# A change to a kernel

A Trainium2 kernel in raw Bass. Each change is traced through the code before it is run; then its result is given, and at the end why.

## The inputs

From the reference program:

~~~python
kernel_name = 'mk_vit_tower_d2_tok_img1024_r4_e45bf7'
~~~

The reference program's inputs, by name, type and shape:

~~~text
x: float32 [32, 3, 96, 96]
L0_tok_W_lin: float32 [256, 768]
L0_tok_b_lin: float32 [256]
L0_tok_class_token: float32 [1, 1, 256]
L0_tok_position_embeddings: float32 [1, 37, 256]
L0_attn_wq: float32 [16, 64, 256]
L0_attn_wk: float32 [16, 64, 256]
L0_attn_wv: float32 [16, 64, 256]
L0_attn_wo: float32 [256, 1024]
L0_ffn_w1: float32 [256, 1024]
L0_ffn_b1: float32 [1024]
L0_ffn_w2: float32 [1024, 256]
L0_ffn_b2: float32 [256]
L1_attn_Wq: float32 [256, 1024]
L1_attn_Wk: float32 [256, 1024]
L1_attn_Wv: float32 [256, 1024]
L1_attn_Wo: float32 [1024, 256]
L1_attn_bo: float32 [256]
L1_ffn_gate_weight: float32 [8, 256]
L1_ffn_w1: float32 [8, 1024, 256]
L1_ffn_b1: float32 [8, 1024]
L1_ffn_w2: float32 [8, 256, 1024]
L1_ffn_b2: float32 [8, 256]
~~~

## The kernel

This version passes the check below. Parts that the changes do not touch are left out, as marked.

~~~python
from contextlib import ExitStack
import concourse.bass as bass
from concourse import mybir
F32 = mybir.dt.float32
F32R = mybir.dt.float32r
BF16 = mybir.dt.bfloat16
I32 = mybir.dt.int32
ALU = mybir.AluOpType
ACT = mybir.ActivationFunctionType
AX_X = mybir.AxisListType.X
P = 128
B, C, IMG, PATCH = 32, 3, 96, 16
SIDE = IMG // PATCH
TOK = SIDE * SIDE + 1
D = 256
KD = D // P
KF = C * PATCH * PATCH // P
HEADS, DH = 16, 64
HD = HEADS * DH
KO = HD // P
FF = 1024
KH = FF // P
E = 8
TOPK = 4 * 256 * 6
NLOG = B * TOK * E
GI = 3
GW = GI * TOK + 1
MASK_ROWS = TOK + GI
NG = -(-B // GI)
NTOK = [min(GI, B - g * GI) * TOK for g in range(NG)]
T = (NG - 1) * GW + NTOK[-1]
GC = 3
CW = GC * GW
NC = -(-NG // GC)
CHUNKS = [(c * CW, min(CW, T - c * CW)) for c in range(NC)]
MW = 2 * -(-T // (2 * NC))
MCHUNKS = [(c * MW, min(MW, T - c * MW)) for c in range(NC)]
GROUPS = [list(range(c * GC, min((c + 1) * GC, NG))) for c in range(NC)]
QH = 4
NQ = HEADS // QH
QUADS = [(c, g, t) for c in range(NC) for g in GROUPS[c] for t in range(NQ)]
NU = NQ // 2
PAIRS = [(c, g, u) for c in range(NC) for g in GROUPS[c] for u in range(NU)]
TAIL = 2
EPS = 1e-5
UNIT = 256.0
MAGIC = 1.5 * 2.0 ** 23
KNOT = 64.0
MAGIC_KNOT = MAGIC * KNOT
BL = 32
BIG = 3.4028234663852886e38
S_POS = 0
S_CLS = S_POS + KD * TOK
S_BLIN = S_CLS + KD
S_BO = S_BLIN + KD
# ... lines 56 to 59 left out
S_GATE = S_B2M + KD * E
S_END = S_GATE + KD * E
SPLITS = 4
NP = KH * NC // 2
PIECE = KD * 1024
WSLOTS = 4
def vit_tower(nc, x, w_lin, weights, small, ident_in, mask_in, b1_in, out):
    with ExitStack() as ctx:
        def sb(name, shape, dt=F32):
            return ctx.enter_context(nc.sbuf_tensor(name, shape, dt))
        def sem(name):
            return ctx.enter_context(nc.semaphore(name))
        h = sb("h", [P, KD, T])
        xn = sb("xn", [P, 2, KD, T], F32R)
        wslot = sb("wslot", [P, WSLOTS, 2, PIECE], F32R)
        raw = sb("raw", [P, 2, PIECE])
        hid = sb("hid", [P, 2, 2, KH * CW], F32R)
        work = sb("work", [P, HEADS, CW])
        vbuf = sb("vbuf", [P, 2, HD])
        probs = sb("probs", [P, 4, QH * GW])
        probsT = sb("probsT", [P, 2, QH * GW])
        xc = sb("xc", [P, KD, CW])
        sq = sb("sq", [P, KD, CW])
        rs = sb("rs", [P, CW])
        rt = sb("rt", [P, CW])
        prm = sb("prm", [P, S_END])
        addT = sb("addT", [P, KD, TOK])
        b1r = sb("b1r", [BL + 1, FF], F32R)
        ones_r = sb("ones_r", [BL + 1, CW], F32R)
        b2u = sb("b2u", [P, KD])
        gateR = sb("gateR", [P, 2, KD * E], F32R)
        ident = sb("ident", [P, P])
# ... lines 92 to 95 left out
        c_magic = sb("c_magic", [P, 2])
        c_knot0 = sb("c_knot0", [P, 1])
        c_knot1 = sb("c_knot1", [P, 1])
# ... lines 99 to 111 left out
        bank = {n: ctx.enter_context(nc.psum_tensor(n, [P, 512], F32))
                for n in ("D0", "D1", "S0", "S1", "T0", "T1", "O0", "O1")}
        BD = [bank["D0"], bank["D1"]]
        BS = [bank["S0"], bank["S1"]]
        BT = [bank["T0"], bank["T1"]]
        BO = [bank["O0"], bank["O1"]]
        BH = BD + BS
        BSCORE = BS + [BO[1]]
        small_in = sem("small_in")
        mats_in = sem("mats_in")
        raw_in = [sem("raw_in0"), sem("raw_in1")]
        patch_in = [sem(f"patch_in{n}") for n in range(NC - 1)]
        high_ready = sem("high_ready")
        start_split = sem("start_split")
        pool_split = sem("pool_split")
        dve_line = sem("dve_line")
        pool_part = sem("pool_part")
        consts = sem("consts")
# ... lines 130 to 157 left out
        h_attn = [sem(f"h_attn{n}") for n in range(2)]
        ff1_mm = sem("ff1_mm")
        ff_t = sem("ff_t")
        ff_abs = sem("ff_abs")
        ff_knot = sem("ff_knot")
        ff_y0 = sem("ff_y0")
        ff_y1 = sem("ff_y1")
        ff_dy = sem("ff_dy")
        ff_frac = sem("ff_frac")
        ff_lin = sem("ff_lin")
        y0_gated = sem("y0_gated")
        ff_q = sem("ff_q")
        ff_pos = sem("ff_pos")
        ff_z = sem("ff_z")
        ff_hi = sem("ff_hi")
        ff_hid = sem("ff_hid")
        ff2_mm = sem("ff2_mm")
        ff2_ev = sem("ff2_ev")
# ... lines 176 to 190 left out
        FIRST_W = 1 + NC
        NSTART = FIRST_W + 1
        NPIECE = FIRST_W + len(weights)
        def piece_split(i):
            return (start_split, i + 1) if i < NSTART else (pool_split, i - NSTART + 1)
        def piece_place(i):
            if i == 0:
                return [wslot[:, WSLOTS - 1, k, 0:KF * D] for k in range(2)]
            if i < FIRST_W:
                c = i - 1
                return [hid[:, c % 2, k, 0:KF * CHUNKS[c][1]] for k in range(2)]
            return [wslot[:, (i - FIRST_W) % WSLOTS, k, :] for k in range(2)]
        def piece_raw(i):
            if 2 <= i <= 3:
                n = KF * CW
                return work[:, :, :].rearrange("p m n -> p (m n)")[:, (i - 2) * n:(i - 2) * n + piece_size(i)]
            if i == 4:
                return vbuf[:, :, :].rearrange("p s n -> p (s n)")[:, 0:piece_size(i)]
            return raw[:, (i if i < 2 else i - 3) % 2, 0:piece_size(i)]
        def landed(eng, i):
            if 2 <= i <= 4:
                eng.wait_ge(patch_in[i - 2], 16)
            else:
                k = i if i < 2 else i - 3
                eng.wait_ge(raw_in[k % 2], 16 * (k // 2 + 1))
        def piece_size(i):
            return KF * D if i == 0 else KF * CHUNKS[i - 1][1] if i < FIRST_W else PIECE
        def place_free(i):
            if i < FIRST_W:
                return (emb_mm, KD * (i - 2)) if i >= 3 else None
            j = i - FIRST_W
            if j < WSLOTS - 1:
                return None
            return [(emb_mm, KD * NC),
                    (qk_mm[0], 16 * (NC - 1) + 8), (qk_mm[0], 16 * NC), (v_mm[0], 2 * NG), (out_mm[0], KD * NC),
                    (ff1_mm, KH * NC), (ff2_mm, KD * NC),
                    (qk_mm[1], 16 * (NC - 1) + 8), (qk_mm[1], 16 * NC), (v_mm[1], 2 * NG), (out_mm[1], KD * NC),
                    ][j - 3] if j < 14 else ((m1_mm, m2_mm)[j % 2], (KH, KD)[j % 2] * NC * ((j - 14) // 2 + 1))
        W_QKVO = [0, 6]
        W_FF, W_MOE = 4, 10
        def weight(j, k, width):
            return wslot[:, j % WSLOTS, k, :].rearrange("p (a n) -> p a n", n=width)
        def wait_weight(eng, j):
            eng.wait_ge(*piece_split(FIRST_W + j))
        def heads(t):
            return [2 * QH * (t // 2) + t % 2 + 2 * i for i in range(QH)]
        def cols(g):
            return slice(g * GW, g * GW + NTOK[g])
        def ff_bufs(p):
            w = CHUNKS[2 * p // KH][1]
            if p % 3 < 2:
                four = [work[:, 8 * (p % 3) + 2 * k:8 * (p % 3) + 2 * k + 2, :] for k in range(4)]
            else:
                flat = vbuf[:, :, :].rearrange("p s n -> p (s n)")
                four = [t.rearrange("p (i n) -> p i n", i=2) for t in
                        [flat[:, 2 * k * CW:2 * (k + 1) * CW] for k in range(3)]
                        + [probs[:, :, :].rearrange("p s n -> p (s n)")[:, 0:2 * CW]]]
            return [t[:, :, 0:w] for t in four]
        def ff_rows(p, k):
            c, m = 2 * p // KH, 2 * p % KH
            return hid[:, c % 2, k, :].rearrange("p (m n) -> p m n", n=CW)[:, m:m + 2, 0:CHUNKS[c][1]]
        def moe_add(pool, e, c, dc):
            a, w = MCHUNKS[c]
            j = (e * NC + c) * KD + dc
            pool.wait_ge(m_y, j + 1)
            if j >= KD * NC:
                pool.wait_ge(h_moe, j - KD * NC + 1)
            nc.gpsimd.tensor_tensor(h[:, dc, a:a + w], h[:, dc, a:a + w], moe_y(j)[:, 0:w],
                                    ALU.add).then_inc(h_moe, 1)
        def moe_first(pool, j):
            c, dc = j // KD, j % KD
            a, w = MCHUNKS[c]
            pool.wait_ge(gb_act, c + 1)
            pool.wait_ge(m_y, j + 1)
            y = moe_y0(j)[:, 0:w]
            nc.gpsimd.tensor_tensor(y, y, moe_gate(0, c)[:, 0:w], ALU.mult).then_inc(y0_gated, 1)
            pool.wait_ge(y0_gated, j + 1)
            nc.gpsimd.tensor_tensor(h[:, dc, a:a + w], h[:, dc, a:a + w], y, ALU.add).then_inc(h_moe, 1)
        def moe_y0(j):
            return vbuf[:, j // 3, j % 3 * CW:(j % 3 + 1) * CW] if j < 6 else probs[:, j - 6, 0:CW]
        def moe_g(s):
            return work[:, s % 4, :]
        def moe_y(j):
            return work[:, 4 + j % 4, :]
        def moe_gate(e, c):
            return work[:, 8 + (e % 2) * NC + c, :]
        def heads_out(k, c, u, a, nt):
            m = QH * u
            return hid[:, c % 2, k, :].rearrange("p (m n) -> p m n", n=CW)[:, m:m + QH, a:a + nt]
        def out_pair(nt):
            return BO[0][:, 0:QH * GW].rearrange("p (m n) -> p m n", n=GW)[:, :, 0:nt]
        def pairs(c):
            mine = [u for u in range(len(PAIRS)) if PAIRS[u][0] == c]
            n = 2 * KO // TAIL
            steps = [(u, ()) for u in mine]
            for k in range(TAIL):
                steps.append((mine[-1] + 1 + k, range(k * n, (k + 1) * n) if c + 1 < NC else ()))
            return mine, steps
        def score_bank(q):
            return BSCORE[q % 3]
        def qk_sides(l, c):
            if c == 0:
                sides = [(2 * l, i) for i in range(2 - l, NC)]
                return {5 * k: v for k, v in enumerate(sides)}, {5 * k + 4: v for k, v in enumerate(sides)}
            if c == 1:
                return {}, {}
            return {2 * KO - 4: (2 * l + 1, c - 2)}, {2 * KO - 1: (2 * l + 1, c - 2)}
        block = ctx.enter_context(nc.Block())
        @block.sync
        def _(sp):
            for i in range(NPIECE):
                if i == FIRST_W or i == FIRST_W + 1:
                    sp.wait_ge(*piece_split(i - FIRST_W))
                elif i > FIRST_W + 1:
                    sp.wait_ge(*piece_split(i - 2))
                if i == 0:
                    src = w_lin
                elif i < FIRST_W:
                    a, w = CHUNKS[i - 1]
                    src = x[:, :, a:a + w]
                else:
                    src = weights[i - FIRST_W]
                dst = piece_raw(i)
                if 0 < i < FIRST_W:
                    dst = dst.rearrange("p (k n) -> p k n", k=KF)
                sp.dma_start(dst, src).then_inc(patch_in[i - 2] if 2 <= i <= 4 else raw_in[(i if i < 2 else i - 3) % 2], 16)
                if i == 1:
                    sp.dma_start(prm[:, :], small).then_inc(small_in, 16)
                    sp.dma_start(ident[:, :], ident_in).then_inc(mats_in, 16)
                    sp.dma_start(maskf, mask_in).then_inc(mats_in, 16)
                    sp.dma_start(b1row[0:1, :], b1_in).then_inc(mats_in, 16)
                    sp.dma_start(b1row[BL:BL + 1, :], b1_in).then_inc(mats_in, 16)
            for c, (a, w) in enumerate(MCHUNKS):
                sp.wait_ge(h_moe, KD * NC * (E - 1) + KD * (c + 1))
                sp.dma_start(out[:, :, a:a + w], h[:, :, a:a + w]).then_inc(stored, 16)
            sp.wait_ge(stored, 16 * NC)
        @block.gpsimd
        def _(pool):
            nc.gpsimd.memset(mean_w[:, :], 1.0 / D).then_inc(consts, 1)
            nc.gpsimd.memset(c_eps[:, :], EPS).then_inc(consts, 1)
            nc.gpsimd.memset(ones_r[:, :].bitcast(F32), 1.0).then_inc(consts, 1)
            nc.gpsimd.memset(b1r[:, :].bitcast(F32), 0.0).then_inc(consts, 1)
            for k, value in enumerate((MAGIC, -MAGIC)):
                nc.gpsimd.memset(c_magic[:, k:k + 1], value).then_inc(consts, 1)
            nc.gpsimd.memset(c_knot0[:, :], MAGIC_KNOT / UNIT).then_inc(consts, 1)
            nc.gpsimd.memset(c_knot1[:, :], (MAGIC_KNOT - KNOT) / UNIT).then_inc(consts, 1)
            def split(i):
                pool.wait_ge(high_ready, i + 1)
                high, low = piece_place(i)
                nc.gpsimd.tensor_tensor(low, piece_raw(i), high.bitcast(F32), ALU.subtract).then_inc(pool_split, 1)
            def split_part(i, k):
                pool.wait_ge(high_ready, i + 1)
                high, low = piece_place(i)
                sl = slice(k * PIECE // SPLITS, (k + 1) * PIECE // SPLITS)
                nc.gpsimd.tensor_tensor(low[:, sl], piece_raw(i)[:, sl], high.bitcast(F32)[:, sl],
                                        ALU.subtract).then_inc(pool_split if k == SPLITS - 1 else pool_part, 1)
            def normalise(l):
                for q in range(len(QUADS)):
                    c, g, t = QUADS[q]
                    nt, k = NTOK[g], QH * (q % 4)
                    pr = probs[0:nt, q % 4, :].rearrange("p (h n) -> p h n", h=QH)[:, :, 0:nt]
                    rb = rsum[0:nt, k:k + QH].rearrange("p (h n) -> p h n", n=1).to_broadcast([nt, QH, nt])
                    pool.wait_ge(s_inv[l], q + 1)
                    nc.gpsimd.tensor_tensor(pr, pr, rb, ALU.mult).then_inc(p_norm[l], 1)
                    k = q - (len(QUADS) - 2 * SPLITS)
                    if k >= 0:
                        split_part(FIRST_W + W_QKVO[l] + 4 + k // SPLITS, k % SPLITS)
            for i in range(NSTART, FIRST_W + W_FF):
                split(i)
            normalise(0)
            for p in range(NP):
                if KH // 2 < p <= 3 * KH // 2:
                    k = p - KH // 2 - 1
                    split_part(FIRST_W + W_FF + 2 + k // SPLITS, k % SPLITS)
            for i in range(FIRST_W + W_MOE - 2, FIRST_W + W_MOE):
                split(i)
            normalise(1)
            for i in range(FIRST_W + W_MOE + 2, FIRST_W + W_MOE + 4):
                split(i)
            for e in range(1, E):
                for c in range(NC):
                    if c == 0 and e + 1 < E:
                        for i in (2, 3):
                            split(FIRST_W + W_MOE + 2 * e + i)
                    if e == 1 and c == 0:
                        for j in range(KD * NC):
                            moe_first(pool, j)
                    for dc in range(KD):
                        moe_add(pool, e, c, dc)
        def split_products(pe, psum, w, xs, n, last_sem, between=None, first=True):
            k = 0
            for i in range(n):
                (wh, wl), (xh, xl) = w(i), xs(i)
                for a, b in ((wh, xh), (wh, xl), (wl, xh)):
                    mm = pe.matmul(psum, a, b, start=(first and k == 0), stop=(k == 3 * n - 1))
                    k += 1
                if between is not None and i == n // 2 - 1:
                    between()
            mm.then_inc(last_sem, 1)
        @block.tensor
        def _(pe):
            def hidden(slot, kk, a, w):
                return [hid[:, slot, k, kk * CW + a:kk * CW + a + w] for k in range(2)]
            def normed(kk, sl):
                return [xn[:, k, kk, sl] for k in range(2)]
# ... lines 396 to 406 left out
            NORMED = [h_set, h_attn[0], h_ff, h_attn[1]]
            def mean(n, c):
                a, w = CHUNKS[c]
                pe.wait_ge(NORMED[n], KD * (c + 1))
                if c >= 1:
                    pe.wait_ge(ln_xc[n], c)
                for k in range(KD):
                    mm = pe.matmul(BT[0][:, 0:w], mean_w[:, :], h[:, k, a:a + w],
                                   start=(k == 0), stop=(k == KD - 1))
                mm.then_inc(ln_mean[n], 1)
            def variance(n, c):
                a, w = CHUNKS[c]
                pe.wait_ge(ln_sq[n], c + 1)
                if c >= 1:
                    pe.wait_ge(ln_out[n], c)
                for k in range(KD):
                    mm = pe.matmul(BT[1][:, 0:w], mean_w[:, :], sq[:, k, 0:w],
                                   start=(k == 0), stop=(k == KD - 1))
                mm.then_inc(ln_var[n], 1)
# ... lines 426 to 570 left out
            def ff_up(c):
                a, w = CHUNKS[c]
                pe.wait_ge(ln_out[1], c + 1)
                if c == 0:
                    wait_weight(pe, W_FF)
                for m in range(KH):
                    s = KH * c + m
                    if s >= 4:
                        pe.wait_ge(ff_t, s - 3)
                    elif s < 2:
                        pe.wait_ge(h_attn[0], KD * (NC - 1) + s + 1)
                    if s == 0:
                        pe.wait_ge(b1_ready, 3)
                    pe.matmul(BH[s % 4][:, 0:w], b1r[:, m * P:(m + 1) * P], ones_r[:, 0:w], start=True, stop=False)
                    split_products(pe, BH[s % 4][:, 0:w],
                                   lambda i: [weight(W_FF, k, FF)[:, i, m * P:(m + 1) * P] for k in range(2)],
                                   lambda i: normed(i, slice(a, a + w)), KD, ff1_mm, first=False)
                    if c == 0 and m == 1:
                        variance(1, 2)
                        mean(1, 3)
                    if c == 0 and m == 3:
                        variance(1, 3)
                    if c >= 2 and m == 1:
                        ff_down(c - 2)
                    if c == 2 and m == KH - 1:
                        mean(2, 0)
                    if c == NC - 1 and m == KH - 2:
                        variance(2, 0)
            def ff_down(c):
                a, w = CHUNKS[c]
                pe.wait_ge(ff_hid, KH * (c + 1))
                if c == 0:
                    wait_weight(pe, W_FF + 1)
                for dc in range(KD):
                    if c >= 1:
                        pe.wait_ge(ff2_ev, KD * (c - 1) + dc + 1)
                    split_products(pe, BO[dc][:, 0:w],
                                   lambda i: [weight(W_FF + 1, k, D)[:, i, dc * P:(dc + 1) * P] for k in range(2)],
                                   lambda i: hidden(c % 2, i, 0, w), KH, ff2_mm)
            for c in range(NC):
                ff_up(c)
            ff_down(NC - 2)
            ff_down(NC - 1)
            attention(1, 2)
            def router():
                pe.wait_ge(params, 5)
                for g in range(NG):
                    pe.wait_ge(ln_out[3], g // GC + 1)
                    split_products(pe, BO[0][0:NTOK[g], g * E:(g + 1) * E],
                                   lambda i: normed(i, cols(g)),
                                   lambda i: [gateR[:, k, i * E:(i + 1) * E] for k in range(2)], KD,
                                   log_mm)
            def sum_counts(i):
                pe.wait_ge(cnt_ready, i + 1)
                pe.matmul(BT[1][:, 0:1], mean_w[:, :], count[:, i % 2:i % 2 + 1], start=True,
                          stop=True).then_inc(cnt_mm, 1)
# ... lines 627 to 651 left out
            def spread_gates(e):
                for c, (a, w) in enumerate(MCHUNKS):
# ... lines 654 to 656 left out
                    for g in range(a // GW, (a + w - 1) // GW + 1):
                        lo, hi = max(a, g * GW), min(a + w, (g + 1) * GW)
                        nt = NTOK[g]
                        mm = pe.matmul(BT[j % 2][:, lo - a:hi - a],
                                       gates[0:nt, g * E + e:g * E + e + 1].to_broadcast([nt, P]),
                                       ident[0:nt, lo - g * GW:hi - g * GW], start=True, stop=True)
                    mm.then_inc(gb_mm, 1)
            def moe_down(e, c):
                a, w = MCHUNKS[c]
# ... lines 666 to 693 left out
        def _(act):
            def high_part(i):
                landed(act, i)
                if place_free(i):
                    act.wait_ge(*place_free(i))
                nc.scalar.activation(piece_place(i)[0], piece_raw(i), ACT.Copy).then_inc(high_ready, 1)
            for i in range(FIRST_W):
                high_part(i)
            nc.scalar.preload_act_table_set("natural_log_exp_and_others")
            act.wait_ge(consts, 8)
            act.wait_ge(small_in, 16)
            def square(n, c):
                w = CHUNKS[c][1]
                act.wait_ge(ln_xc[n], c + 1)
                if c >= 1:
                    act.wait_ge(ln_var[n], c)
                nc.scalar.activation(sq[:, :, 0:w], xc[:, :, 0:w], ACT.Square).then_inc(ln_sq[n], 1)
            def inv_root(n, c):
                w = CHUNKS[c][1]
                act.wait_ge(ln_var[n], c + 1)
                if c >= 1:
                    act.wait_ge(ln_out[n], c)
                nc.scalar.activation(rt[:, 0:w], BT[1][:, 0:w], ACT.Ln,
                                     bias=c_eps[:, 0:1]).then_inc(ln_ln[n], 1)
                act.wait_ge(ln_ln[n], c + 1)
                nc.scalar.activation(rs[:, 0:w], rt[:, 0:w], ACT.Exp, scale=-0.5).then_inc(ln_rs[n], 1)
            def attention(l):
                def move_q(c, ms):
                    if not ms:
                        return
                    w = CHUNKS[c][1]
                    means, variances = qk_sides(l, c)
                    for m in ms:
                        act.wait_ge(qk_mm[l], 2 * KO * c + m + 1)
                        nc.scalar.activation(work[:, m, 0:w], BH[m % 4][:, 0:w], ACT.Copy,
                                             scale=DH ** -0.5 if m < KO else 1.0).then_inc(qk_act[l], 1)
                        if l == 0 and c == 0 and m == 7:
                            high_part(FIRST_W + 3)
                        if m - 1 in means:
                            square(*means[m - 1])
                        if c == 0 and m in variances:
                            inv_root(*variances[m])
                def move_v(g):
                    act.wait_ge(v_mm[l], 2 * g + 1)
                    if g >= 2:
                        act.wait_ge(o_mm[l], NU * (g - 1))
                    nc.scalar.activation(vbuf[0:NTOK[g], g % 2, 0:512], BD[0][0:NTOK[g], :],
                                         ACT.Copy).then_inc(v_act[l], 1)
                def exps(q):
                    c, g, t = QUADS[q]
# ... lines 744 to 753 left out
                def high_out(u):
                    c, g, half = PAIRS[u]
                    nt, a = NTOK[g], g * GW - CHUNKS[c][0]
                    act.wait_ge(o_mm[l], u + 1)
                    if c >= 2:
                        act.wait_ge(out_mm[l], KD * (c - 1))
                    nc.scalar.activation(heads_out(0, c, half, a, nt), out_pair(nt),
                                         ACT.Copy).then_inc(o_high[l], 1)
                move_q(0, range(2 * KO))
                move_v(0)
                for c in range(NC):
                    mine, steps = pairs(c)
                    if c == NC - 1:
                        high_part(FIRST_W + W_QKVO[l] + 4)
                        high_part(FIRST_W + W_QKVO[l] + 5)
                    for u, ms in steps:
                        move_q(c + 1, ms)
                        if u in mine:
# ... lines 772 to 790 left out
            def ff_load(s):
                v = ff_bufs(s // 2)[0][:, s % 2, :]
                act.wait_ge(ff1_mm, s + 1)
                if s // 2 >= 3:
                    act.wait_ge(ff_z, s // 2 - 2)
                nc.scalar.activation(v, BH[s % 4][:, 0:CHUNKS[s // KH][1]], ACT.Identity,
                                     bias=c_magic[:, 0:1], scale=UNIT).then_inc(ff_t, 1)
            def ff_distance(p):
                v, a, y1, y0 = ff_bufs(p)
                act.wait_ge(ff_t, 2 * p + 2)
                if p >= 3:
                    act.wait_ge(ff_q, p - 2)
                nc.scalar.activation(a, v, ACT.Abs, bias=c_magic[:, 1:2]).then_inc(ff_abs, 1)
            def ff_knots(p):
                v, a, y1, y0 = ff_bufs(p)
                act.wait_ge(ff_knot, p + 1)
                if p >= 3:
                    act.wait_ge(ff_hid, 2 * (p - 2))
                nc.scalar.activation(y0, y1, ACT.Gelu, bias=c_knot0[:, 0:1], scale=-1.0 / UNIT).then_inc(ff_y0, 1)
                act.wait_ge(ff_frac, p + 1)
                act.wait_ge(ff_y0, p + 1)
                nc.scalar.activation(y1, y1, ACT.Gelu, bias=c_knot1[:, 0:1], scale=-1.0 / UNIT).then_inc(ff_y1, 1)
            def ff_high(p):
                c = 2 * p // KH
                act.wait_ge(ff_z, p + 1)
                if c >= 2:
                    act.wait_ge(ff2_mm, KD * (c - 1))
                nc.scalar.activation(ff_rows(p, 0), ff_bufs(p)[3], ACT.Identity,
                                     bias=c_magic[:, 1:2]).then_inc(ff_hi, 1)
            for p in range(-1, NP + 2):
                if p >= 2:
                    ff_high(p - 2)
                if 0 <= p < NP:
                    ff_knots(p)
                if p + 1 < NP:
                    ff_load(2 * p + 2)
                    ff_load(2 * p + 3)
                    ff_distance(p + 1)
                if p == -1:
                    inv_root(1, 2)
                    square(1, 3)
# ... lines 832 to 843 left out
            def spread(e):
                for c, (a, w) in enumerate(MCHUNKS):
                    j = e * NC + c
                    act.wait_ge(gb_mm, j + 1)
                    if e >= 2:
                        act.wait_ge(m_y, KD * ((e - 2) * NC + c + 1))
                    nc.scalar.activation(moe_gate(e, c)[:, 0:w], BT[j % 2][:, 0:w], ACT.Copy).then_inc(gb_act, 1)
            for s in range(E * NC * KH):
                e, c, m = s // (NC * KH), s // KH % NC, s % KH
# ... lines 853 to 863 left out
                nc.scalar.activation(moe_g(s)[:, 0:w], BH[s % 4][:, 0:w], ACT.Gelu_apprx_tanh,
                                     bias=prm[:, S_B1M + e * KH + m:S_B1M + e * KH + m + 1]).then_inc(m_gelu, 1)
                if c == 1 and m == KH - 1 and e >= 1:
                    if e == 1:
# ... lines 868 to 870 left out
        def _(dve):
            done = [0]
            def tick(ins):
                done[0] += 1
                ins.then_inc(dve_line, 1)
                return done[0]
            def link(ins):
                dve.wait_ge(dve_line, tick(ins))
# ... lines 879 to 891 left out
            def low_part(i):
                dve.wait_ge(high_ready, i + 1)
                high, low = piece_place(i)
                nc.vector.tensor_tensor(low, piece_raw(i), high.bitcast(F32), ALU.subtract).then_inc(start_split, 1)
# ... lines 896 to 916 left out
            def finish(n, c):
                a, w = CHUNKS[c]
                dve.wait_ge(ln_rs[n], c + 1)
                r, t = rs[:, 0:w], rt[:, 0:w]
                link(nc.vector.tensor_tensor(t, r, r, ALU.mult))
                link(nc.vector.scalar_tensor_tensor(t, BT[1][:, 0:w], EPS, t, ALU.add, ALU.mult))
                link(nc.vector.tensor_scalar(t, t, -0.5, 1.5, ALU.mult, ALU.add))
                link(nc.vector.tensor_tensor(r, t, r, ALU.mult))
                x2 = xc[:, :, 0:w]
                rb = rs[:, 0:w].rearrange("p (a n) -> p a n", a=1).to_broadcast([P, KD, w])
                link(nc.vector.tensor_tensor(x2, x2, rb, ALU.mult))
                link(nc.vector.tensor_copy(xn[:, 0, :, a:a + w], x2))
                nc.vector.tensor_tensor(xn[:, 1, :, a:a + w], x2, xn[:, 0, :, a:a + w].bitcast(F32),
                                        ALU.subtract).then_inc(ln_out[n], 1)
# ... lines 931 to 957 left out
                def move_v(g):
                    dve.wait_ge(v_mm[l], 2 * g + 2)
                    if g >= 2:
                        dve.wait_ge(o_mm[l], NU * (g - 1))
                    nc.vector.tensor_copy(vbuf[0:NTOK[g], g % 2, 512:HD], BD[1][0:NTOK[g], :]).then_inc(v_dve[l], 1)
                def row_max(q):
                    c, g, t = QUADS[q]
                    nt = NTOK[g]
                    dve.wait_ge(s_mm[l], q // 2 + 1)
                    k = QH * (q % 4)
                    nc.vector.tensor_reduce(
                        negmax[0:nt, k:k + QH],
                        score_bank(q)[0:nt, 0:QH * GW].rearrange("p (h n) -> p h n", h=QH)[:, :, 0:nt], AX_X, ALU.max,
                        negate=True).then_inc(s_max[l], 1)
                def invert_sums(q):
                    c, g, t = QUADS[q]
                    nt, k = NTOK[g], QH * (q % 4)
                    dve.wait_ge(s_exp[l], QH * (q + 1))
                    nc.vector.reciprocal(rsum[0:nt, k:k + QH], sums[0:nt, k:k + QH]).then_inc(s_inv[l], 1)
# ... lines 977 to 986 left out
                def low_out(u):
                    c, g, half = PAIRS[u]
                    nt, a = NTOK[g], g * GW - CHUNKS[c][0]
                    dve.wait_ge(o_high[l], u + 1)
                    nc.vector.tensor_tensor(heads_out(1, c, half, a, nt), out_pair(nt),
                                            heads_out(0, c, half, a, nt).bitcast(F32),
                                            ALU.subtract).then_inc(o_low[l], 1)
                def add_out(c):
                    a, w = CHUNKS[c]
                    for dc in range(KD):
                        dve.wait_ge(out_mm[l], KD * c + dc + 1)
                        if l == 0:
                            ins = nc.vector.tensor_tensor(h[:, dc, a:a + w], BD[dc][:, 0:w], h[:, dc, a:a + w],
                                                          ALU.add)
                        else:
                            ins = nc.vector.scalar_tensor_tensor(
                                h[:, dc, a:a + w], BD[dc][:, 0:w], prm[:, S_BO + dc:S_BO + dc + 1],
                                h[:, dc, a:a + w], ALU.add, ALU.add)
                        ins.then_inc(h_attn[l], 1)
# ... lines 1006 to 1035 left out
                    add_out(c)
            attention(0)
            def ff_find(p):
                v, a, kn, y0 = ff_bufs(p)
                dve.wait_ge(ff_abs, p + 1)
                if p >= 3:
                    dve.wait_ge(ff_lin, p - 2)
                nc.vector.tensor_scalar(kn, a, -(KNOT - 1) / 2, MAGIC_KNOT, ALU.add, ALU.add).then_inc(ff_knot, 1)
                dve.wait_ge(ff_knot, p + 1)
                nc.vector.scalar_tensor_tensor(a, kn, MAGIC_KNOT, a, ALU.subtract, ALU.subtract).then_inc(ff_frac, 1)
                nc.vector.tensor_scalar(v, v, MAGIC, None, ALU.max).then_inc(ff_pos, 1)
            def ff_interp(p):
                v, a, y1, y0 = ff_bufs(p)
                dve.wait_ge(ff_y1, p + 1)
                nc.vector.tensor_tensor(y1, y1, y0, ALU.subtract).then_inc(ff_dy, 1)
                dve.wait_ge(ff_dy, p + 1)
                nc.vector.tensor_tensor(a, a, y1, ALU.mult).then_inc(ff_lin, 1)
                dve.wait_ge(ff_lin, p + 1)
                nc.vector.scalar_tensor_tensor(y0, y0, KNOT, a, ALU.mult, ALU.subtract).then_inc(ff_q, 1)
            def ff_round(p):
                v, a, dy, y0 = ff_bufs(p)
                dve.wait_ge(ff_q, p + 1)
                dve.wait_ge(ff_pos, p + 1)
                nc.vector.scalar_tensor_tensor(y0, y0, UNIT / KNOT, v, ALU.mult, ALU.add).then_inc(ff_z, 1)
            def ff_low(p):
                dve.wait_ge(ff_hi, p + 1)
                nc.vector.scalar_tensor_tensor(ff_rows(p, 1), ff_bufs(p)[3], MAGIC, ff_rows(p, 0).bitcast(F32),
                                               ALU.subtract, ALU.subtract).then_inc(ff_hid, 2)
            def ff_out(c):
                a, w = CHUNKS[c]
                for dc in range(KD):
                    dve.wait_ge(ff2_mm, KD * c + dc + 1)
                    t = rt[:, 0:w]
                    nc.vector.tensor_scalar(t, BO[dc][:, 0:w], b2u[:, dc:dc + 1], MAGIC, ALU.add,
                                            ALU.add).then_inc(ff2_ev, 1)
                    dve.wait_ge(ff2_ev, KD * c + dc + 1)
                    link(nc.vector.tensor_scalar(t, t, MAGIC, 1.0 / UNIT, ALU.subtract, ALU.mult))
                    nc.vector.tensor_tensor(h[:, dc, a:a + w], h[:, dc, a:a + w], t, ALU.add).then_inc(h_ff, 1)
                    dve.wait_ge(h_ff, KD * c + dc + 1)
            for p in range(NP + 2):
                if p < NP:
                    ff_find(p)
                if p >= 2:
                    ff_low(p - 2)
                if 1 <= p <= NP:
                    ff_interp(p - 1)
                if 1 <= p <= NP:
                    ff_round(p - 1)
                if p == 0:
                    finish(1, 2)
                    center(1, 3)
# ... lines 1087 to 1102 left out
            def start_search():
                dve.wait_ge(log_mm, NG)
                link(nc.vector.tensor_copy(logits[0:NTOK[0], 0:full], BO[0][0:NTOK[0], 0:full]))
                link(nc.vector.tensor_copy(logits[0:NTOK[-1], full:], BO[0][0:NTOK[-1], full:NG * E]))
                link(nc.vector.memset(found[:, :], 0))
# ... lines 1108 to 1134 left out
            def gate():
                link(nc.vector.tensor_scalar(kth[:, :], found[:, :].bitcast(F32), sign[:, 0:1], None, ALU.mult))
                link(nc.vector.scalar_tensor_tensor(gates[0:NTOK[0], 0:full], logits[0:NTOK[0], 0:full],
                                                    kth[0:NTOK[0], 0:1], logits[0:NTOK[0], 0:full],
                                                    ALU.is_ge, ALU.mult))
                nc.vector.scalar_tensor_tensor(gates[0:NTOK[-1], full:], logits[0:NTOK[-1], full:],
                                               kth[0:NTOK[-1], 0:1], logits[0:NTOK[-1], full:],
                                               ALU.is_ge, ALU.mult).then_inc(gates_ready, 1)
# ... lines 1143 to 1153 left out
            def moe_out(e, c):
                for dc in range(KD):
                    moe_out1(e, c, dc)
# ... lines 1157 to 1192 left out
def layout(i):
    import numpy as np
    def rows(a):
        k = a.shape[0] // P
        return a.reshape(k, P, -1).transpose(1, 0, 2).reshape(P, -1)
    i = {k: np.asarray(v) for k, v in i.items()}
    col = np.array([g * GW + t for g in range(NG) for t in range(NTOK[g])])
    patch = np.array([c for n, c in enumerate(col) if n % TOK])
    px = i["x"].reshape(B, C, SIDE, PATCH, SIDE, PATCH).transpose(1, 3, 5, 0, 2, 4).reshape(C * PATCH * PATCH, -1)
    xt = np.zeros((C * PATCH * PATCH, T), np.float32)
    xt[:, patch] = px
    a = {"x": xt.reshape(KF, P, T).transpose(1, 0, 2), "w_lin": rows(i["L0_tok_W_lin"].T)}
    a["attn0"] = np.stack([rows(i[f"L0_attn_w{n}"].reshape(HD, D).T) for n in "qkv"]
                          + [rows(i["L0_attn_wo"].T)])
    a["ffn"] = np.stack([rows(i["L0_ffn_w1"]), rows(i["L0_ffn_w2"])])
    a["attn1"] = np.stack([rows(i[f"L1_attn_W{n}"]) for n in "qkvo"])
    w1, w2 = i["L1_ffn_w1"], i["L1_ffn_w2"]
    a["moe"] = np.stack([rows(w.T) for e in range(E) for w in (w1[e], w2[e])])
    a["small"] = np.concatenate(
        [rows(i["L0_tok_position_embeddings"][0].T)]
        + [rows(v.reshape(-1, 1)) for v in (i["L0_tok_class_token"], i["L0_tok_b_lin"], i["L1_attn_bo"],
                                            i["L0_ffn_b1"], i["L0_ffn_b2"])]
        + [rows(i["L1_ffn_b1"][e].reshape(-1, 1)) for e in range(E)]
        + [rows(i["L1_ffn_b2"].T), rows(i["L1_ffn_gate_weight"].T)], axis=1)
    t = np.arange(GW)
    r = np.arange(DH)[:, None]
    place, image = r, r - TOK
    u = ((t % TOK == place) | (t // TOK == image)) & (r < MASK_ROWS)
    late = (t % TOK > place) & (r < TOK)
    other = (t // TOK != image) & (r >= TOK) & (r < MASK_ROWS)
    a["b1"] = i["L0_ffn_b1"].reshape(1, FF)
    a["ident"] = np.eye(P, dtype=np.float32)
    rows3 = np.stack([np.where(late | other, -1e30, 0.0), np.where(other, -1e30, 0.0),
                      np.where(u, 1.0, 0.0)], axis=1).astype(np.float32)
    a["mask"] = np.concatenate([rows3, rows3], axis=0)
    return {f"in_{k}": np.ascontiguousarray(v) for k, v in a.items()}, col
def kernel(**inputs):
    import concourse.bacc as bacc
    from concourse.bass_utils import run_bass_kernel_spmd
    arrays, col = layout(inputs)
    nc = bacc.Bacc("TRN2", target_bir_lowering=False, num_devices=1)
    args = {n: nc.dram_tensor(n, a.shape, F32, kind="ExternalInput").ap() for n, a in arrays.items()}
    out = nc.dram_tensor("out", (P, KD, T), F32, kind="ExternalOutput").ap()
    weights = [args[f"in_{name}"][i] for name in ("attn0", "ffn", "attn1", "moe")
# ... lines 1237 to 1243 left out
~~~

## The check

Each version is built for the chip and then run in the instruction-level simulator with its race detector on. The run must end, and the outputs must be finite and agree with the reference within bounds. A version can fail by a data race, a semaphore race, a deadlock, NaN or inf, wrong values, a read of memory that it has not written, or a refusal by the build. The simulator fills memory that was never written with NaN and refuses most reads of bytes that still belong to an earlier tile.

## Change 1, to the kernel above

~~~diff
--- before.py
+++ after.py
@@ -46,7 +46,8 @@
 UNIT = 256.0
 MAGIC = 1.5 * 2.0 ** 23
 KNOT = 64.0
-MAGIC_KNOT = MAGIC * KNOT
+MAGIC_BITS = 0x4B400000
+KNOT_BITS = int(KNOT) - 1
 BL = 32
 BIG = 3.4028234663852886e38
 S_POS = 0
@@ -75,6 +76,8 @@
         raw = sb("raw", [P, 2, PIECE])
         hid = sb("hid", [P, 2, 2, KH * CW], F32R)
         work = sb("work", [P, HEADS, CW])
+        ffs = sb("ffs", [P, 6, CW])
+        w2f = sb("w2f", [P, PIECE])
         vbuf = sb("vbuf", [P, 2, HD])
         probs = sb("probs", [P, 4, QH * GW])
         probsT = sb("probsT", [P, 2, QH * GW])
@@ -84,8 +87,8 @@
         rt = sb("rt", [P, CW])
         prm = sb("prm", [P, S_END])
         addT = sb("addT", [P, KD, TOK])
-        b1r = sb("b1r", [BL + 1, FF], F32R)
-        ones_r = sb("ones_r", [BL + 1, CW], F32R)
+        b1r = sb("b1r", [P, FF], F32R)
+        ones_r = sb("ones_r", [P, CW], F32R)
         b2u = sb("b2u", [P, KD])
         gateR = sb("gateR", [P, 2, KD * E], F32R)
         ident = sb("ident", [P, P])
@@ -158,7 +161,7 @@
         h_attn = [sem(f"h_attn{n}") for n in range(2)]
         ff1_mm = sem("ff1_mm")
         ff_t = sem("ff_t")
-        ff_abs = sem("ff_abs")
+        w2_in = sem("w2_in")
         ff_knot = sem("ff_knot")
         ff_y0 = sem("ff_y0")
         ff_y1 = sem("ff_y1")
@@ -167,9 +170,7 @@
         ff_lin = sem("ff_lin")
         y0_gated = sem("y0_gated")
         ff_q = sem("ff_q")
-        ff_pos = sem("ff_pos")
         ff_z = sem("ff_z")
-        ff_hi = sem("ff_hi")
         ff_hid = sem("ff_hid")
         ff2_mm = sem("ff2_mm")
         ff2_ev = sem("ff2_ev")
@@ -191,8 +192,13 @@
         FIRST_W = 1 + NC
         NSTART = FIRST_W + 1
         NPIECE = FIRST_W + len(weights)
+        W2_FF = FIRST_W + 5
+        def past(i):
+            return 1 if i > W2_FF else 0
+        def ring(i):
+            return i if i < 2 else i - 3 - past(i)
         def piece_split(i):
-            return (start_split, i + 1) if i < NSTART else (pool_split, i - NSTART + 1)
+            return (start_split, i + 1) if i < NSTART else (pool_split, i - NSTART + 1 - past(i))
         def piece_place(i):
             if i == 0:
                 return [wslot[:, WSLOTS - 1, k, 0:KF * D] for k in range(2)]
@@ -206,12 +212,12 @@
                 return work[:, :, :].rearrange("p m n -> p (m n)")[:, (i - 2) * n:(i - 2) * n + piece_size(i)]
             if i == 4:
                 return vbuf[:, :, :].rearrange("p s n -> p (s n)")[:, 0:piece_size(i)]
-            return raw[:, (i if i < 2 else i - 3) % 2, 0:piece_size(i)]
+            return raw[:, ring(i) % 2, 0:piece_size(i)]
         def landed(eng, i):
             if 2 <= i <= 4:
                 eng.wait_ge(patch_in[i - 2], 16)
             else:
-                k = i if i < 2 else i - 3
+                k = ring(i)
                 eng.wait_ge(raw_in[k % 2], 16 * (k // 2 + 1))
         def piece_size(i):
             return KF * D if i == 0 else KF * CHUNKS[i - 1][1] if i < FIRST_W else PIECE
@@ -238,17 +244,20 @@
             return slice(g * GW, g * GW + NTOK[g])
         def ff_bufs(p):
             w = CHUNKS[2 * p // KH][1]
-            if p % 3 < 2:
-                four = [work[:, 8 * (p % 3) + 2 * k:8 * (p % 3) + 2 * k + 2, :] for k in range(4)]
+            def pair(t, k):
+                return t[:, 2 * k * CW:2 * (k + 1) * CW].rearrange("p (i n) -> p i n", i=2)
+            if p % 3 == 0:
+                flat = vbuf[:, :, :].rearrange("p s n -> p (s n)")
+                three = [pair(flat, k) for k in range(3)]
+            elif p % 3 == 1:
+                three = ([pair(probs[:, :, :].rearrange("p s n -> p (s n)"), k) for k in range(2)]
+                         + [pair(probsT[:, :, :].rearrange("p s n -> p (s n)"), 0)])
             else:
-                flat = vbuf[:, :, :].rearrange("p s n -> p (s n)")
-                four = [t.rearrange("p (i n) -> p i n", i=2) for t in
-                        [flat[:, 2 * k * CW:2 * (k + 1) * CW] for k in range(3)]
-                        + [probs[:, :, :].rearrange("p s n -> p (s n)")[:, 0:2 * CW]]]
-            return [t[:, :, 0:w] for t in four]
-        def ff_rows(p, k):
+                three = [ffs[:, 2 * k:2 * k + 2, :] for k in range(3)]
+            return [t[:, :, 0:w] for t in three]
+        def ff_rows(p):
             c, m = 2 * p // KH, 2 * p % KH
-            return hid[:, c % 2, k, :].rearrange("p (m n) -> p m n", n=CW)[:, m:m + 2, 0:CHUNKS[c][1]]
+            return work[:, KH * (c % 2) + m:KH * (c % 2) + m + 2, 0:CHUNKS[c][1]]
         def moe_add(pool, e, c, dc):
             a, w = MCHUNKS[c]
             j = (e * NC + c) * KD + dc
@@ -299,10 +308,13 @@
         @block.sync
         def _(sp):
             for i in range(NPIECE):
+                if i == W2_FF:
+                    sp.dma_start(w2f[:, :], weights[i - FIRST_W]).then_inc(w2_in, 16)
+                    continue
                 if i == FIRST_W or i == FIRST_W + 1:
                     sp.wait_ge(*piece_split(i - FIRST_W))
                 elif i > FIRST_W + 1:
-                    sp.wait_ge(*piece_split(i - 2))
+                    sp.wait_ge(*piece_split(i - 3 if i - 2 <= W2_FF < i else i - 2))
                 if i == 0:
                     src = w_lin
                 elif i < FIRST_W:
@@ -313,7 +325,7 @@
                 dst = piece_raw(i)
                 if 0 < i < FIRST_W:
                     dst = dst.rearrange("p (k n) -> p k n", k=KF)
-                sp.dma_start(dst, src).then_inc(patch_in[i - 2] if 2 <= i <= 4 else raw_in[(i if i < 2 else i - 3) % 2], 16)
+                sp.dma_start(dst, src).then_inc(patch_in[i - 2] if 2 <= i <= 4 else raw_in[ring(i) % 2], 16)
                 if i == 1:
                     sp.dma_start(prm[:, :], small).then_inc(small_in, 16)
                     sp.dma_start(ident[:, :], ident_in).then_inc(mats_in, 16)
@@ -332,14 +344,14 @@
             nc.gpsimd.memset(b1r[:, :].bitcast(F32), 0.0).then_inc(consts, 1)
             for k, value in enumerate((MAGIC, -MAGIC)):
                 nc.gpsimd.memset(c_magic[:, k:k + 1], value).then_inc(consts, 1)
-            nc.gpsimd.memset(c_knot0[:, :], MAGIC_KNOT / UNIT).then_inc(consts, 1)
-            nc.gpsimd.memset(c_knot1[:, :], (MAGIC_KNOT - KNOT) / UNIT).then_inc(consts, 1)
+            nc.gpsimd.memset(c_knot0[:, :], -MAGIC / UNIT).then_inc(consts, 1)
+            nc.gpsimd.memset(c_knot1[:, :], (KNOT - MAGIC) / UNIT).then_inc(consts, 1)
             def split(i):
-                pool.wait_ge(high_ready, i + 1)
+                pool.wait_ge(high_ready, i + 1 - past(i))
                 high, low = piece_place(i)
                 nc.gpsimd.tensor_tensor(low, piece_raw(i), high.bitcast(F32), ALU.subtract).then_inc(pool_split, 1)
             def split_part(i, k):
-                pool.wait_ge(high_ready, i + 1)
+                pool.wait_ge(high_ready, i + 1 - past(i))
                 high, low = piece_place(i)
                 sl = slice(k * PIECE // SPLITS, (k + 1) * PIECE // SPLITS)
                 nc.gpsimd.tensor_tensor(low[:, sl], piece_raw(i)[:, sl], high.bitcast(F32)[:, sl],
@@ -353,7 +365,7 @@
                     pool.wait_ge(s_inv[l], q + 1)
                     nc.gpsimd.tensor_tensor(pr, pr, rb, ALU.mult).then_inc(p_norm[l], 1)
                     k = q - (len(QUADS) - 2 * SPLITS)
-                    if k >= 0:
+                    if k >= 0 and FIRST_W + W_QKVO[l] + 4 + k // SPLITS != W2_FF:
                         split_part(FIRST_W + W_QKVO[l] + 4 + k // SPLITS, k % SPLITS)
             for i in range(NSTART, FIRST_W + W_FF):
                 split(i)
@@ -600,13 +612,15 @@
                 a, w = CHUNKS[c]
                 pe.wait_ge(ff_hid, KH * (c + 1))
                 if c == 0:
-                    wait_weight(pe, W_FF + 1)
+                    pe.wait_ge(w2_in, 16)
                 for dc in range(KD):
                     if c >= 1:
                         pe.wait_ge(ff2_ev, KD * (c - 1) + dc + 1)
-                    split_products(pe, BO[dc][:, 0:w],
-                                   lambda i: [weight(W_FF + 1, k, D)[:, i, dc * P:(dc + 1) * P] for k in range(2)],
-                                   lambda i: hidden(c % 2, i, 0, w), KH, ff2_mm)
+                    w2 = w2f[:, :].rearrange("p (a n) -> p a n", n=D)
+                    for i in range(KH):
+                        mm = pe.matmul(BO[dc][:, 0:w], w2[:, i, dc * P:(dc + 1) * P],
+                                       work[:, KH * (c % 2) + i, 0:w], start=(i == 0), stop=(i == KH - 1))
+                    mm.then_inc(ff2_mm, 1)
             for c in range(NC):
                 ff_up(c)
             ff_down(NC - 2)
@@ -765,7 +779,8 @@
                     mine, steps = pairs(c)
                     if c == NC - 1:
                         high_part(FIRST_W + W_QKVO[l] + 4)
-                        high_part(FIRST_W + W_QKVO[l] + 5)
+                        if l == 1:
+                            high_part(FIRST_W + W_QKVO[l] + 5)
                     for u, ms in steps:
                         move_q(c + 1, ms)
                         if u in mine:
@@ -792,40 +807,32 @@
                 v = ff_bufs(s // 2)[0][:, s % 2, :]
                 act.wait_ge(ff1_mm, s + 1)
                 if s // 2 >= 3:
-                    act.wait_ge(ff_z, s // 2 - 2)
+                    act.wait_ge(ff_q, s // 2 - 2)
                 nc.scalar.activation(v, BH[s % 4][:, 0:CHUNKS[s // KH][1]], ACT.Identity,
                                      bias=c_magic[:, 0:1], scale=UNIT).then_inc(ff_t, 1)
-            def ff_distance(p):
-                v, a, y1, y0 = ff_bufs(p)
-                act.wait_ge(ff_t, 2 * p + 2)
-                if p >= 3:
-                    act.wait_ge(ff_q, p - 2)
-                nc.scalar.activation(a, v, ACT.Abs, bias=c_magic[:, 1:2]).then_inc(ff_abs, 1)
             def ff_knots(p):
-                v, a, y1, y0 = ff_bufs(p)
+                v, y1, y0 = ff_bufs(p)
                 act.wait_ge(ff_knot, p + 1)
                 if p >= 3:
                     act.wait_ge(ff_hid, 2 * (p - 2))
-                nc.scalar.activation(y0, y1, ACT.Gelu, bias=c_knot0[:, 0:1], scale=-1.0 / UNIT).then_inc(ff_y0, 1)
-                act.wait_ge(ff_frac, p + 1)
+                nc.scalar.activation(y0, y1, ACT.Gelu, bias=c_knot0[:, 0:1], scale=1.0 / UNIT).then_inc(ff_y0, 1)
                 act.wait_ge(ff_y0, p + 1)
-                nc.scalar.activation(y1, y1, ACT.Gelu, bias=c_knot1[:, 0:1], scale=-1.0 / UNIT).then_inc(ff_y1, 1)
-            def ff_high(p):
+                nc.scalar.activation(y1, y1, ACT.Gelu, bias=c_knot1[:, 0:1], scale=1.0 / UNIT).then_inc(ff_y1, 1)
+            def ff_hidden(p):
                 c = 2 * p // KH
                 act.wait_ge(ff_z, p + 1)
                 if c >= 2:
                     act.wait_ge(ff2_mm, KD * (c - 1))
-                nc.scalar.activation(ff_rows(p, 0), ff_bufs(p)[3], ACT.Identity,
-                                     bias=c_magic[:, 1:2]).then_inc(ff_hi, 1)
+                nc.scalar.activation(ff_rows(p), ff_bufs(p)[2], ACT.Identity,
+                                     bias=c_magic[:, 1:2]).then_inc(ff_hid, 2)
             for p in range(-1, NP + 2):
                 if p >= 2:
-                    ff_high(p - 2)
+                    ff_hidden(p - 2)
                 if 0 <= p < NP:
                     ff_knots(p)
                 if p + 1 < NP:
                     ff_load(2 * p + 2)
                     ff_load(2 * p + 3)
-                    ff_distance(p + 1)
                 if p == -1:
                     inv_root(1, 2)
                     square(1, 3)
@@ -1036,31 +1043,34 @@
                     add_out(c)
             attention(0)
             def ff_find(p):
-                v, a, kn, y0 = ff_bufs(p)
-                dve.wait_ge(ff_abs, p + 1)
+                v, kn, y0 = ff_bufs(p)
+                dve.wait_ge(ff_t, 2 * p + 2)
                 if p >= 3:
                     dve.wait_ge(ff_lin, p - 2)
-                nc.vector.tensor_scalar(kn, a, -(KNOT - 1) / 2, MAGIC_KNOT, ALU.add, ALU.add).then_inc(ff_knot, 1)
+                nc.vector.tensor_scalar(kn.bitcast(I32), v.bitcast(I32), -1 - KNOT_BITS, None,
+                                        ALU.bitwise_and).then_inc(ff_knot, 1)
+            def ff_part(p):
+                v, kn, y0 = ff_bufs(p)
                 dve.wait_ge(ff_knot, p + 1)
-                nc.vector.scalar_tensor_tensor(a, kn, MAGIC_KNOT, a, ALU.subtract, ALU.subtract).then_inc(ff_frac, 1)
-                nc.vector.tensor_scalar(v, v, MAGIC, None, ALU.max).then_inc(ff_pos, 1)
-            def ff_interp(p):
-                v, a, y1, y0 = ff_bufs(p)
+                nc.vector.tensor_scalar(v.bitcast(I32), v.bitcast(I32), KNOT_BITS, MAGIC_BITS, ALU.bitwise_and,
+                                        ALU.bitwise_or).then_inc(ff_frac, 1)
+            def ff_slope(p):
+                v, y1, y0 = ff_bufs(p)
                 dve.wait_ge(ff_y1, p + 1)
                 nc.vector.tensor_tensor(y1, y1, y0, ALU.subtract).then_inc(ff_dy, 1)
+            def ff_line(p):
+                v, dy, y0 = ff_bufs(p)
                 dve.wait_ge(ff_dy, p + 1)
-                nc.vector.tensor_tensor(a, a, y1, ALU.mult).then_inc(ff_lin, 1)
+                dve.wait_ge(ff_frac, p + 1)
+                nc.vector.scalar_tensor_tensor(v, v, MAGIC, dy, ALU.subtract, ALU.mult).then_inc(ff_lin, 1)
+            def ff_sum(p):
+                v, dy, y0 = ff_bufs(p)
                 dve.wait_ge(ff_lin, p + 1)
-                nc.vector.scalar_tensor_tensor(y0, y0, KNOT, a, ALU.mult, ALU.subtract).then_inc(ff_q, 1)
+                nc.vector.scalar_tensor_tensor(y0, y0, KNOT, v, ALU.mult, ALU.add).then_inc(ff_q, 1)
             def ff_round(p):
-                v, a, dy, y0 = ff_bufs(p)
+                v, dy, y0 = ff_bufs(p)
                 dve.wait_ge(ff_q, p + 1)
-                dve.wait_ge(ff_pos, p + 1)
-                nc.vector.scalar_tensor_tensor(y0, y0, UNIT / KNOT, v, ALU.mult, ALU.add).then_inc(ff_z, 1)
-            def ff_low(p):
-                dve.wait_ge(ff_hi, p + 1)
-                nc.vector.scalar_tensor_tensor(ff_rows(p, 1), ff_bufs(p)[3], MAGIC, ff_rows(p, 0).bitcast(F32),
-                                               ALU.subtract, ALU.subtract).then_inc(ff_hid, 2)
+                nc.vector.tensor_scalar(y0, y0, UNIT / KNOT, MAGIC, ALU.mult, ALU.add).then_inc(ff_z, 1)
             def ff_out(c):
                 a, w = CHUNKS[c]
                 for dc in range(KD):
@@ -1073,13 +1083,16 @@
                     nc.vector.tensor_tensor(h[:, dc, a:a + w], h[:, dc, a:a + w], t, ALU.add).then_inc(h_ff, 1)
                     dve.wait_ge(h_ff, KD * c + dc + 1)
             for p in range(NP + 2):
+                if 1 <= p <= NP:
+                    ff_slope(p - 1)
                 if p < NP:
                     ff_find(p)
-                if p >= 2:
-                    ff_low(p - 2)
                 if 1 <= p <= NP:
-                    ff_interp(p - 1)
+                    ff_line(p - 1)
+                if p < NP:
+                    ff_part(p)
                 if 1 <= p <= NP:
+                    ff_sum(p - 1)
                     ff_round(p - 1)
                 if p == 0:
                     finish(1, 2)
@@ -1230,7 +1243,8 @@
     import concourse.bacc as bacc
     from concourse.bass_utils import run_bass_kernel_spmd
     arrays, col = layout(inputs)
-    nc = bacc.Bacc("TRN2", target_bir_lowering=False, num_devices=1)
+    nc = bacc.Bacc("TRN2", target_bir_lowering=False, num_devices=1,
+                   dynamic_dma_scratch_size=512)
     args = {n: nc.dram_tensor(n, a.shape, F32, kind="ExternalInput").ap() for n, a in arrays.items()}
     out = nc.dram_tensor("out", (P, KD, T), F32, kind="ExternalOutput").ap()
     weights = [args[f"in_{name}"][i] for name in ("attn0", "ffn", "attn1", "moe")
~~~

### Trace

1. Hunks in order.
- Constants: `MAGIC_KNOT` goes; `MAGIC_BITS`, `KNOT_BITS` = 63 arrive.
- SBUF: `ffs` [128,6,336] and `w2f` [128,2048] are new; `b1r`, `ones_r` grow from 33 to 128 partitions.
- Semaphores: `ff_abs` becomes `w2_in`; `ff_pos`, `ff_hi` go.
- `W2_FF` = 10, `past`, `ring`: renumber `raw_in`, `pool_split`, `high_ready`.
- `ff_bufs`: three buffers in `vbuf`, `probs`+`probsT`, or `ffs`; `ff_rows` moves from `hid` to `work`.
- Sync: piece 10 goes straight to `w2f`.
- Pool: new knot constants; split of piece 10 skipped.
- `ff_down`: float32 matmuls on `w2f`, `work`.
- ScalarE: `high_part(10)` and `ff_distance` go; waits change; `ff_hidden` increments `ff_hid`.
- VectorE: `ff_find`, `ff_part`, `ff_slope`, `ff_line`, `ff_sum`, `ff_round`; `ff_low` goes.
- Build: `dynamic_dma_scratch_size=512`.

2. Constants. TOK=37, GW=112, NG=11, T=1120+74=1194, CW=336, NC=4, widths 336, 336, 336, 186. NP=16, FIRST_W=5, NSTART=6.

3. SBUF space, bytes per partition. h 9552, xn 19104, wslot 65536, raw 16384, hid 43008, work 21504, vbuf 8192, probs 7168, probsT 3584, xc+sq 5376, rs+rt 2688: 202096. Then addT 296, b1r 4096, ones_r 1344, b2u 8, gateR 128, ident 512, c_magic and knots 16: 208496. New: 8064+8192 = 16256, giving 224752. The partition holds 229376; less 512 leaves 228864, so about 3,900 remain for `prm` and the tensors left out. The old version reserved 16384 for scratch, so it had about 212,800−208,496, about 4,300, for them. The margin shrinks by 384 bytes; the total cannot be formed, since those allocations are not printed. More partitions for `b1r` cost nothing, and both memsets cover `[:, :]`: zero rows times ones add 0.

4. Ring renumbering. ring(9)=6, ring(11)=7, ring(12)=8, ring(13)=9. Piece 9 lands in `raw[0]`, awaited at `raw_in0` ≥ 64 (pieces 0, 5, 7, 9). Piece 11 goes to `raw[1]`, last held by piece 8; sync waits `piece_split(8)` = (pool_split, 3). Piece 12 goes to `raw[0]` and waits `piece_split(9)` = 4. Piece 13 waits `piece_split(11)` = 11−6+1−1 = 5. Pool order is 6, 7, 8, 9, 11, so the counts match. `high_ready` for piece 11 is 11: pieces 0 to 9 give 10, piece 11 gives one more. `w2f` has one writer and `ff_down(0)` waits `w2_in` ≥ 16.

5. Wslot 1 for piece 14 (j=9): `place_free` entry 6 is (ff2_mm, 8), unchanged and still reached, because the new loop increments `ff2_mm` once per dc.

6. First writes into the moved buffers. `ff_load(0)` writes `vbuf` and `ff_load(2)` writes `probs` after `ff1_mm`; those matmuls wait on `h_attn[0]` ≥ 7 and ≥ 8, which follow the last output projection. `ff_slope`'s y0 in `probsT` and `ff_rows` in `work` come later on the same chain. The attention readers are partly left out, so the chain is taken only as far as printed. Sizes: 2016 of 2048 in `vbuf`, 1344 of 1792 in `probs`, 672 of 896 in `probsT`.

7. `v` of set p%3. Last reader is `ff_sum(p)`, which increments `ff_q` to p+1. `ff_load` for p+3 waits `ff_q` ≥ (p+3)−2 = p+1. For p=0: `ff_load(6)` waits 1. That closes it. `ff_part(p)` overwrites `v` after `ff_knot` ≥ p+1, the completion of its reader `ff_find(p)`.

8. `kn`/`y1`. Written by `ff_find(p)`, read and rewritten by `ff_knots(p)` behind `ff_knot` and `ff_y0`. The dropped `ff_frac` wait guarded a VectorE read of `kn`; `ff_part` no longer reads `kn`. Last reader is `ff_line(p)`; `ff_find(p+3)` waits `ff_lin` ≥ p+1, its increment.

9. `y0`. `ff_slope(p)` reads it after `ff_y1`, which follows `ff_y0`. `ff_sum` waits `ff_lin`, which follows `ff_dy`. `ff_round` waits `ff_q`; `ff_hidden` waits `ff_z`. `ff_knots(p+3)` waits `ff_hid` ≥ 2(p+1), now raised by `ff_hidden(p)`; for p=0 that is issued in trip 2, before `ff_knots(3)`.

10. `work` rows. Chunk c uses rows 8(c%2) to 8(c%2)+7. `ff_down(c)` waits `ff_hid` ≥ 8(c+1), four pairs times 2. `ff_hidden(8)` (c=2) waits `ff2_mm` ≥ 2, both dc of `ff_down(0)`. `ff_hidden(12)` waits 4.

11. Afterwards, attention(1). `move_q(0)` writes `work` after `qk_mm[1]`, matmuls issued after `ff_down(3)`. The Trainium skill, "PSUM — Partial Sum Buffer", states that matmuls start and complete in program order, so those reads are finished. `move_v` and `probs` writes follow matmuls issued after `ff_down(3)`'s wait `ff_hid` ≥ 32.

12. Deadlock? ScalarE trip p: `ff_hidden(p−2)` needs VectorE trip p−1, whose waits are `ff_knots(p−2)` and `ff_t` ≥ 2p, from ScalarE trip p−2. The loads for pair p+1 need `ff_q` ≥ p−1, also VectorE trip p−1. `ff_down(0)` sits after s=17 and needs `ff_hidden(3)` in trip 5, which needs only s ≤ 11. `ff_hidden(8)` in trip 10 needs `ff_down(0)`, whose predecessors need `ff_t` ≥ 14 (trip 5). Loads 18 and 19 in trip 8 come behind `ff_down(0)`, which is already free. `ff_hidden(12)` needs `ff_down(1)` after s=25, with `ff_hid` ≥ 16 from trip 9. No cycle appears. `ff_out`'s placement is left out.

13. Values. v = MAGIC + n with n = round(256x); 0x4B400000 is 1.5·2^23, spacing 1. MAGIC's low six bits are 0, so `& -64` gives MAGIC + 64·floor(n/64), negative n included (n=−1 gives −64, remainder 63). y0 = Gelu(kn/256 − MAGIC/256), y1 one knot of 0.25 higher. `ff_part` gives MAGIC + f; `ff_line` f·dy; `ff_sum` 64·y0 + f·dy; times 4 plus MAGIC rounds to an integer. The old code used gelu(x) = relu(x) + gelu(−|x|) on the same symmetric knot grid, and relu is linear between knots. The interpolants agree; only rare rounding by one unit of 1/256 can differ. The scale 256 matches `b2u` and `1.0 / UNIT` in `ff_out`.

14. Legality. The Trainium skill, "DVE: scalar operands, raw-bit mode, write accounting and state across instructions", says bitwise operations are exact on raw 32-bit lanes with immediates as raw patterns; both ops in `ff_part` are bitwise. How the builder encodes −64 is not shown. The new matmuls have both operands float32, 336 columns or fewer, `start` on i=0. No printed DMA is issued from GpSimd, the user of the descriptor scratch.

15. Weighing. No fault is certain. Open risks, in order met: the 384-byte tighter SBUF budget, the immediate −64, then values near the top-k threshold. The riskiest new access is `ff_hidden` rewriting `work` rows read by `ff_down`, closed by `act.wait_ge(ff2_mm, KD * (c - 1))`. The version is expected to pass.

Verdict before the run: it passes the check (chance of passing: 66 in 100).

### Result

The version passed the check.

## Why change 1 passed

A near version read memory that it had not written, or went out of bounds:

~~~text
RuntimeError: Attempt to read data for sbuf tensor hid (id: 12) accessed memory that's potentially conflicting with
  - hid_whole (line 79, 
~~~

From that version to this one (the hunks that bear on the fault; 9 others are left out):

~~~diff
--- before.py
+++ after.py
@@ -73,12 +73,10 @@
         h = sb("h", [P, KD, T])
         xn = sb("xn", [P, 2, KD, T], F32R)
-        with nc.sbuf_tensor("wslot_whole", [P, WSLOTS, 2, PIECE], F32) as wslot_whole:
-            pass
         wslot = sb("wslot", [P, WSLOTS, 2, PIECE], F32R)
         raw = sb("raw", [P, 2, PIECE])
-        with nc.sbuf_tensor("hid_whole", [P, 2, 2, KH * CW], F32) as hid_whole:
-            pass
         hid = sb("hid", [P, 2, 2, KH * CW], F32R)
         work = sb("work", [P, HEADS, CW])
+        ffs = sb("ffs", [P, 6, CW])
+        w2f = sb("w2f", [P, PIECE])
         vbuf = sb("vbuf", [P, 2, HD])
         probs = sb("probs", [P, 4, QH * GW])
@@ -244,13 +245,18 @@
         def ff_bufs(p):
             w = CHUNKS[2 * p // KH][1]
-            if p % 3 < 2:
-                three = [work[:, 8 * (p % 3) + 2 * k:8 * (p % 3) + 2 * k + 2, :] for k in range(3)]
+            def pair(t, k):
+                return t[:, 2 * k * CW:2 * (k + 1) * CW].rearrange("p (i n) -> p i n", i=2)
+            if p % 3 == 0:
+                flat = vbuf[:, :, :].rearrange("p s n -> p (s n)")
+                three = [pair(flat, k) for k in range(3)]
+            elif p % 3 == 1:
+                three = ([pair(probs[:, :, :].rearrange("p s n -> p (s n)"), k) for k in range(2)]
+                         + [pair(probsT[:, :, :].rearrange("p s n -> p (s n)"), 0)])
             else:
-                flat = vbuf[:, :, :].rearrange("p s n -> p (s n)")
-                three = [flat[:, 2 * k * CW:2 * (k + 1) * CW].rearrange("p (i n) -> p i n", i=2) for k in range(3)]
+                three = [ffs[:, 2 * k:2 * k + 2, :] for k in range(3)]
             return [t[:, :, 0:w] for t in three]
         def ff_rows(p):
             c, m = 2 * p // KH, 2 * p % KH
-            return hid_whole[:, c % 2, 0, :].rearrange("p (m n) -> p m n", n=CW)[:, m:m + 2, 0:CHUNKS[c][1]]
+            return work[:, KH * (c % 2) + m:KH * (c % 2) + m + 2, 0:CHUNKS[c][1]]
         def moe_add(pool, e, c, dc):
             a, w = MCHUNKS[c]
@@ -604,13 +613,12 @@
                 pe.wait_ge(ff_hid, KH * (c + 1))
                 if c == 0:
-                    wait_weight(pe, W_FF + 1)
+                    pe.wait_ge(w2_in, 16)
                 for dc in range(KD):
                     if c >= 1:
                         pe.wait_ge(ff2_ev, KD * (c - 1) + dc + 1)
-                    w2 = wslot_whole[:, (W_FF + 1) % WSLOTS, 0, :].rearrange("p (a n) -> p a n", n=D)
+                    w2 = w2f[:, :].rearrange("p (a n) -> p a n", n=D)
                     for i in range(KH):
-                        mm = pe.matmul(BO[dc][:, 0:w],
-                                       w2[:, i, dc * P:(dc + 1) * P],
-                                       hid_whole[:, c % 2, 0, i * CW:i * CW + w], start=(i == 0), stop=(i == KH - 1))
+                        mm = pe.matmul(BO[dc][:, 0:w], w2[:, i, dc * P:(dc + 1) * P],
+                                       work[:, KH * (c % 2) + i, 0:w], start=(i == 0), stop=(i == KH - 1))
                     mm.then_inc(ff2_mm, 1)
             for c in range(NC):
~~~

`ff_down` now multiplies plain float32 operands, while `hid` and `wslot` are declared `F32R`. The weak point is where the hidden rows live. This version keeps them in `work`, a live float32 tensor: `ff_rows` returns `work[:, KH * (c % 2) + m:...]` and the matmul reads `work[:, KH * (c % 2) + i, 0:w]`. Writer and reader use one name. `pe.wait_ge(ff_hid, KH * (c + 1))` and `act.wait_ge(ff2_mm, KD * (c - 1))` order them. The weight gets its own tensor, `w2f`.

The near version opened `hid_whole`, closed it with `pass`, then allocated `hid`. The message shows that the two overlap. Its `ff_rows` wrote `hid_whole[:, c % 2, 0, :]`, and a read under the name `hid` was refused. The rule comes from the check and the message: most reads of bytes that belong to another tensor are refused.

The message names no instruction. The reader is likely layer 1's output projection, which is left out. `heads_out` rewrites 111 columns of each full 112-column group, so the gap columns keep their last writer unless a left-out line rewrites them. In the passing kernel every printed write to these bytes uses `hid`; in the near version `ff_rows` wrote them as `hid_whole`. Whether the alias would harm a chip: not run.

The trace in hindsight. Step 10 holds: `work` rows are ordered by `ff_hid` ≥ 8(c+1) and by `ff2_mm` ≥ 2 and ≥ 4. Steps 4 and 7 to 9 closed the renumbered counts and the buffer reuse.

Step 6 is false in one phrase. Under first writes it lists "`ff_slope`'s y0 in `probsT`". `ff_slope` only reads y0; `ff_knots(1)` writes it first.

The pass settles the open doubts for the build and the simulator only: SBUF fits, the immediate −64 is accepted, and the values agree.

Resting on left-out lines, among others: step 3 (unprinted allocations, the filling of `b1r`), step 4 (some `high_part` calls), steps 6 and 11 (attention readers and writers), step 12 (placement of `ff_out`), step 13 (the filling of `b2u`).

To carry over. When a change needs a float32 operand in place of a float32r buffer, check that every byte later read, gap columns included, was last written under the name that reads it. A closed tensor kept as an alias over a live one led to a refused read here, while a live tensor of the right dtype passed.
